# A change to a kernel

A Trainium2 kernel in Tile for eight cores. Each change is traced through the code before it is run; then its result is given, and at the end why.

## The inputs

From the reference program:

~~~python
kernel_name = 'mk_conv_preact_d2_conv_nchw192_b24503'
~~~

The reference program's inputs, by name, type and shape, before any split over the cores:

~~~text
x: bfloat16 [8, 192, 64, 64]
L0_conv_w1: bfloat16 [24, 192]
L0_conv_b1: bfloat16 [24]
L0_conv_a1: bfloat16 [1]
L0_conv_w2: bfloat16 [24, 192]
L0_conv_b2: bfloat16 [24]
L0_conv_a2: bfloat16 [1]
L0_conv_wa: bfloat16 [192, 192]
L0_conv_ba: bfloat16 [192]
L0_conv_aa: bfloat16 [1]
L1_conv_m0: bfloat16 [192, 3, 1]
L1_conv_m1: bfloat16 [192, 3, 3]
L1_conv_m2: bfloat16 [192, 3, 3]
L1_conv_m3: bfloat16 [192, 1, 3]
L1_conv_b0: bfloat16 [192, 3, 1]
L1_conv_b1: bfloat16 [192, 3, 1]
L1_conv_b2: bfloat16 [192, 3, 1]
L1_conv_b3: bfloat16 [192, 1, 1]
L1_conv_f0: bfloat16 [192, 3, 1]
L1_conv_f1: bfloat16 [192, 3, 1]
L1_conv_f2: bfloat16 [192, 3, 1]
~~~

## The kernel

This version passes the check below. Parts that the changes do not touch are left out, as marked.

~~~python
from contextlib import ExitStack
import ml_dtypes
import numpy as np
import concourse.bass as bass
from concourse import mybir
BF = mybir.dt.bfloat16
F = mybir.dt.float32
I32 = mybir.dt.int32
AF = mybir.ActivationFunctionType
ALU = mybir.AluOpType
AX = mybir.AxisListType
ENG = mybir.EngineType
NSET = 9
UNITS = [(0, k) for k in range(8)] + [(4 + i, 0) for i in range(4)] + [(t, k) for t in range(1, 4) for k in range(8)] + [(8, 7)]
NU = len(UNITS)
PACK = [(u // 3, u % 3) for u in range(33)] + [(11, 0), (11, 1), (12, 0), (12, 1)]
NPACK = 13
NDR = 6
GSC = 1.0 / (6.0 * 4096)
GN1 = (3072.0, 2560.0)
SAFE = 3600.0
def input_shard_spec():
    return {"x": (("core_a", "core_b", "hbm"), None, None, None)}
def _chan(t, r):
    c = r % 42
    if t < 4:
        return 42 * t + c
    if t < 8:
        return 168 + 6 * (t - 4) + c % 6
    return 168 + c if c < 24 else None
SEL = []
for _t in range(NSET):
    for _h in range(2):
        if any(_chan(_t, r) is not None and _chan(_t, r) // 96 == _h for r in range(42)):
            SEL.append((_t, _h))
def _consts():
    p96 = np.arange(96)
    g96 = (p96[:, None] // 6 == p96[None, :] // 6).astype(np.float32) / (6.0 * 4096)
    r = np.arange(126)
    mask = (r[:, None] % 42 == np.arange(42)[None, :]).astype(np.float32)
    big = np.zeros((128, 128 + 96 + 128 + 42 + 4 + 126 + 192), np.float32)
    big[:, 0:128] = np.eye(128, dtype=np.float32)
    big[:96, 128:224] = g96
    q = np.arange(128)
    krow = q % 32 < 24
    big[:, 224:352] = (krow[:, None] & krow[None, :] & (q[:, None] % 32 == q[None, :] % 32)) / 4096.0
    big[:126, 352:394] = mask
    for i in range(4):
        big[:, 394 + i] = (q // 32 == i) & (q % 32 < 24)
    sel = np.zeros((96, len(SEL), 126), np.float32)
    for n, (t, h) in enumerate(SEL):
        for rr in range(126):
            ch = _chan(t, rr)
            if ch is not None and ch // 96 == h:
                gbase = (ch % 96) // 6 * 6
                sel[gbase : gbase + 6, n, rr] = 1.0
    for h in range(2):
        big[:96, 524 + 96 * h : 620 + 96 * h] = g96 * GN1[h]
    big[:96, 398:524] = sel[:, 0, :] * GSC
    return big, sel.reshape(96, -1).astype(ml_dtypes.bfloat16)
def kernel(tc, ins, outs):
    nc = tc.nc
    out = outs[0]
    v, s, g, te, sy = nc.vector, nc.scalar, nc.gpsimd, nc.tensor, nc.sync
    big, sel = _consts()
    cdram = nc.inline_tensor(big, name="ktable")
    sdram = nc.inline_tensor(sel, name="kselect")
    odram = nc.inline_tensor(np.ones((1, 8192), dtype=ml_dtypes.bfloat16), name="kones")
    x = ins["x"].rearrange("b c h w -> (b c) (h w)")
    outc = out.rearrange("b c h w -> c b (h w)")
    with ExitStack() as top:
        cp = top.enter_context(tc.sbuf_pool(name="const", bufs=1))
        dp = top.enter_context(tc.tile_pool(name="dram", bufs=1, space=bass.MemoryType.DRAM))
        C = cp.tile([128, big.shape[1]], F, name="C")
        SL = cp.tile([96, len(SEL), 126], BF, name="SL")
        m3 = cp.tile([96, 2, 2, 3], BF, name="m3")
        mr = cp.tile([96, 2, 2], F, name="mr")
        wz = cp.tile([128, 512], BF, name="wz")
        v.memset(wz[:], 0.0)
        identb = cp.tile([128, 128], BF, name="identb")
        selb = cp.tile([128, 4], BF, name="selb")
        XR = cp.tile([126, 4, 4096], BF, name="XR")
        XS = cp.tile([126, 5, 512], BF, name="XS")
        x2pack = cp.tile([126, NPACK, 512], BF, name="x2pack")
        RW = cp.tile([126, NSET, 16], F, name="RW")
        WX = cp.tile([128, 2, NSET, 126], BF, name="WX")
        W1 = cp.tile([126, NSET, 126], BF, name="W1")
        W2 = cp.tile([128, NSET, 126], BF, name="W2")
        W3 = cp.tile([128, 2, NSET, 210], BF, name="W3")
        st2 = cp.tile([96, 2, 7, 6], F, name="st2")
        sa2 = cp.tile([96, 2, 2, 2], F, name="sa2")
        wk = top.enter_context(tc.sbuf_pool(name="l1w", bufs=2))
        xhs = [cp.tile([128, 512], BF, name=f"xh{i}") for i in range(3)]
        u1s = [cp.tile([128, 2, 512], BF, name=f"u1{i}") for i in range(4)]
        mv2 = cp.tile([96, 2, 2], F, name="mv2")
        me2 = cp.tile([96, 2, 2], F, name="me2")
        gm2 = cp.tile([126, NSET, 2], F, name="gm2")
        va2 = cp.tile([126, NSET], F, name="va2")
        rs2 = cp.tile([126, NSET], F, name="rs2")
        nm2 = cp.tile([126, NSET], F, name="nm2")
        sz = cp.tile([126, NSET], F, name="sz")
        bz = cp.tile([126, 2, NSET], F, name="bz")
        s.preload_act_table_set("natural_log_exp_and_others")
        x2d = dp.tile([192, 4096], BF, name="x2d")
        mhalf = cp.tile([128, NSET], F, name="mhalf")
        g.memset(mhalf[:], -0.5)
        ident = C[:, 0:128]
        g96 = C[:96, 128:224]
        kmean = C[:, 224:352]
        mask42 = C[:126, 352:394]
        with ExitStack() as att:
            ap = att.enter_context(tc.sbuf_pool(name="att", bufs=1))
            X = ap.tile([97, 2, 4096], BF, name="X")
            Q = ap.tile([128, 4096], BF, name="Q")
            K = ap.tile([128, 1024], BF, name="K")
            V = ap.tile([128, 32, 193], BF, name="V")
            def warm(dst, n):
                for _ in range(n):
                    te.matmul(dst, wz[:, 0:128], wz[:], start=True, stop=True)
            xh = x.rearrange("(h p) n -> p h n", p=96)
            w1n = ap.tile([64, 192], BF, name="w1n")
            wan = ap.tile([96, 2, 192], BF, name="wan")
            al = ap.tile([128, 3], BF, name="al")
            W = ap.tile([97, 2, 256], BF, name="W")
# ... lines 125 to 127 left out
            for k in range(4):
                eng = sy if k % 2 == 0 else s
                eng.dma_start(out=X[0:96, :, k * 1024 : (k + 1) * 1024], in_=xh[:, :, k * 1024 : (k + 1) * 1024])
            sy.dma_start(out=wan[:], in_=ins["L0_conv_wa"].rearrange("(h p) c -> p h c", p=96))
            sy.dma_start(out=C[:], in_=cdram[:, :])
            sy.dma_start(out=w1n[0:24, :], in_=ins["L0_conv_w1"][:, :])
            sy.dma_start(out=w1n[32:56, :], in_=ins["L0_conv_w2"][:, :])
            sy.dma_start(out=X[96:97, :, :].rearrange("p a b -> p (a b)"), in_=odram[:, :])
# ... lines 136 to 138 left out
            for i, nm in enumerate(("a1", "a2", "aa")):
                g.dma_start(out=al[:, i : i + 1], in_=ins["L0_conv_" + nm][:].unsqueeze(0).to_broadcast([128, 1]))
            R = ap.tile([96, 2, 43], BF, name="R")
            st1 = ap.tile([96, 2, 6, 6], F, name="st1")
            mv1 = ap.tile([96, 2, 2], F, name="mv1")
            sa1 = ap.tile([96, 3, 2], F, name="sa1")
            alf = ap.tile([128, 3], F, name="alf")
            var1 = ap.tile([96, 2], F, name="var1")
            rs1 = ap.tile([96, 2], F, name="rs1")
            nmp = ap.tile([96, 2, 2, 97], BF, name="nmp")
            nm1 = ap.tile([96, 2], F, name="nm1")
            g.memset(nmp[:], 0.0)
            NVP = 3
            sp = ap.tile([96, 2, 24], F, name="sp")
            e1 = ap.tile([96, 2, 24], F, name="e1")
            tf = ap.tile([96, 2, 9], F, name="tf")
            bb = ap.tile([96, 2, 10], F, name="bb")
            flag = ap.tile([1, 1], I32, name="flag")
            g.memset(V[:, :, 192:193], 1.0)
            sp_ = att.enter_context(tc.psum_pool(name="sps", bufs=3))
            mb = att.enter_context(tc.sbuf_pool(name="mb", bufs=2))
            with ExitStack() as pro:
                pp = pro.enter_context(tc.psum_pool(name="pro", bufs=1))
                pw = pro.enter_context(tc.sbuf_pool(name="prow", bufs=1))
                rl = pro.enter_context(tc.sbuf_pool(name="rl", bufs=3))
                jk = pw.tile([96, 1024], BF, name="jk")
                Y32 = pw.tile([128, 1024], F, name="Y32")
                Yq = pw.tile([128, 1024], BF, name="Yq")
                SQ = pw.tile([128, 2, 1024], BF, name="SQ")
                ks = pw.tile([128, 2], F, name="ks")
                km = pw.tile([128, 1], F, name="km")
                nkm = pw.tile([128, 1], F, name="nkm")
                nmx = pw.tile([128, 2], F, name="nmx")
                mx2 = pw.tile([1, 2], F, name="mx2")
                pro.enter_context(tc.manual_schedule(engines={ENG.PE, ENG.Activation, ENG.DVE, ENG.Pool}))
                scr = pp.tile([128, 512], F, name="scr", tag="scr")
                for t_ in xhs:
                    v.memset(t_[96:128], 1.0)
                warm(scr[:], 24)
                for i, (h, a, b) in enumerate(((0, 1024, 2048), (1, 1024, 2048), (1, 3584, 4096))):
                    s.activation(jk[:, 0 : b - a], X[0:96, h, a:b], AF.Identity, accum_out=sa1[:, i, 0:1])
                    s.activation(jk[:, 0 : b - a], X[0:96, h, a:b], AF.Square, accum_out=sa1[:, i, 1:2])
                for n, k in enumerate((0, 1, 4, 5, 6, 7)):
                    for h in range(2):
                        if (h, k) != (1, 7):
                            v.bn_stats(out=st1[:, h, n, :], in_=X[0:96, h, 512 * k : 512 * k + 512])
                    if k == 5:
                        v.tensor_copy(out=identb[:], in_=ident)
                        v.tensor_copy(out=selb[:], in_=C[:, 394:398])
                for h in (1, 0):
                    v.bn_aggr(out=mv1[:, h, :], in_=st1[:, h, 0 : 6 - h, :])
                v.tensor_tensor(out=var1[:], in0=mv1[:, :, 0], in1=mv1[:, :, 0], op=ALU.mult)
                v.tensor_tensor(out=mv1[:, :, 1], in0=mv1[:, :, 1], in1=var1[:], op=ALU.add)
                v.tensor_scalar(out=alf[:], in0=al[:], scalar1=-1.0, scalar2=1.0, op0=ALU.mult, op1=ALU.add)
                pts = []
                for h in range(2):
                    pt = sp_.tile([96, 256], BF, name="pt", tag="S")
                    te.transpose(pt[:, 0:64], w1n[:, 96 * h : 96 * h + 96], identb[:64, :64])
                    for n in range(2):
                        te.transpose(pt[:, 64 + 96 * n : 160 + 96 * n], wan[:, n, 96 * h : 96 * h + 96], identb[:96, :96])
                    pts.append(pt)
                warm(scr[:], 4)
                gs = pp.tile([96, 2, 2], F, name="gs", tag="small")
                te.matmul(gs[:].rearrange("p a b -> p (a b)"), g96, sa1[:, 0:2, :].rearrange("p a b -> p (a b)"), start=True, stop=False, skip_group_check=True)
                te.matmul(gs[:, 1, :], g96, sa1[:, 2, :], start=False, stop=False, skip_group_check=True)
                for h in range(2):
                    te.matmul(gs[:, h, :], C[:96, 524 + 96 * h : 620 + 96 * h], mv1[:, h, :], start=False, stop=True, skip_group_check=True)
                warm(scr[:], 7)
                v.tensor_scalar(out=nm1[:], in0=gs[:, :, 0], scalar1=-1.0, scalar2=None, op0=ALU.mult)
                v.tensor_tensor(out=var1[:], in0=nm1[:], in1=nm1[:], op=ALU.mult)
                v.tensor_tensor(out=var1[:], in0=gs[:, :, 1], in1=var1[:], op=ALU.subtract)
                v.tensor_scalar(out=var1[:], in0=var1[:], scalar1=0.0, scalar2=1e-5, op0=ALU.max, op1=ALU.add)
                g.tensor_tensor(out=rs1[:], in0=var1[:], in1=mhalf[:96, 0:2], op=ALU.pow)
                v.tensor_copy(out=nmp[:, :, 0, 96], in_=nm1[:])
                v.tensor_tensor(out=nmp[:, :, 1, 96], in0=nm1[:], in1=nmp[:, :, 0, 96], op=ALU.subtract)
                v.tensor_scalar(out=W[0:96, 0, :], in0=pts[0][:], scalar1=rs1[:, 0:1], scalar2=None, op0=ALU.mult)
                s.activation(W[0:96, 1, :], pts[1][:], AF.Identity, scale=rs1[:, 1:2])
                def qkmm(ps, d, c, h, b):
                    for a in range(4):
                        o0 = 1024 * a + 512 * b
                        te.matmul(ps[32 * a : 32 * a + 32, d, :], W[:, h, c : c + 32], X[:, h, o0 : o0 + 512], start=h == 0, stop=h == 1, skip_group_check=True)
                def qkev(ps, d, dst, **kw):
                    r = rl.tile([128, 512], F, name="r", tag="r")
                    s.activation(r[:], ps[:, d, :], AF.Relu, scale=-1.0)
                    v.scalar_tensor_tensor(out=dst, in0=r[:], scalar=alf[:, d : d + 1], in1=ps[:, d, :], op0=ALU.mult, op1=ALU.add, **kw)
                qkp = [sp_.tile([128, 2, 512], F, name="qkp", tag="S") for _ in range(2)]
                for b in range(2):
                    qkmm(qkp[b], 1, 32, 0, b)
                pbv = pp.tile([97, 256], F, name="pbv", tag="small")
                for i in range(4):
                    h, l = i // 2, i % 2
                    te.matmul(pbv[:], nmp[:, h, l, :], W[0:96, h, :], start=i == 0, stop=i == 3)
                v.tensor_copy(out=W[96:97, 1, :], in_=pbv[96:97, :])
                for b in range(2):
                    qkmm(qkp[b], 0, 0, 0, b)
                for b in range(2):
                    qkmm(qkp[b], 1, 32, 1, b)
                for b in range(2):
                    qkmm(qkp[b], 0, 0, 1, b)
                for b in range(2):
                    qkev(qkp[b], 1, Y32[:, 512 * b : 512 * b + 512], accum_out=ks[:, b : b + 1])
                for b in range(2):
                    c = slice(512 * b, 512 * b + 512)
                    qkev(qkp[b], 0, Yq[:, c])
                    if b == 0:
                        for a in range(4):
                            sy.dma_start(out=Q[32 * a : 32 * a + 32, c], in_=Yq[0:32, c])
                        pk = pp.tile([128, 2], F, name="pk", tag="small")
                        te.matmul(pk[:], kmean, ks[:], start=True, stop=True)
                        v.tensor_reduce(out=km[:], in_=pk[:], axis=AX.X, op=ALU.add)
                        v.tensor_scalar(out=nkm[:], in0=km[:], scalar1=-1.0, scalar2=None, op0=ALU.mult)
                        v.tensor_scalar(out=K[:, 0:512], in0=Y32[:, 0:512], scalar1=km[:], scalar2=None, op0=ALU.subtract)
                        s.activation(K[:, 512:1024], Y32[:, 512:1024], AF.Identity, bias=nkm[:])
                        v.tensor_tensor(out=SQ[:, 1, 0:512], in0=K[:, 0:512], in1=K[:, 0:512], op=ALU.mult)
                        s.activation(SQ[:, 1, 512:1024], K[:, 512:1024], AF.Square)
                    v.tensor_tensor(out=SQ[:, 0, c], in0=Yq[:, c], in1=Yq[:, c], op=ALU.mult)
                for b in range(4):
                    (sy if b % 2 == 0 else g).dma_start(out=Q[32 * b : 32 * b + 32, 512:1024], in_=Yq[0:32, 512:1024])
                for a in range(1, 4):
                    for b in range(4):
                        (sy if b % 2 == 0 else g).dma_start(out=Q[32 * b : 32 * b + 32, 1024 * a : 1024 * a + 1024], in_=Yq[32 * a : 32 * a + 32, :])
                def vmm(i, pool, tag):
                    pv = pool.tile([128, 2, 512], F, name="pv", tag=tag)
                    for b in range(4):
                        m = 8 * b + i
                        dst = pv[:, b // 2, 192 * (b % 2) : 192 * (b % 2) + 192]
                        for h in range(2):
                            te.matmul(dst, X[:, h, 128 * m : 128 * m + 128], W[:, h, 64:256], start=(h == 0 and b % 2 == 0), stop=h == 1, skip_group_check=True)
                    return pv
                def vout(i, pv, pool):
                    src = pv[:, :, 0:384]
                    r = pool.tile([128, 768], F, name="rv", tag="rv")
                    rv = r[:].rearrange("p (a c) -> p a c", a=2)
                    s.activation(rv, src, AF.Relu, scale=-1.0)
                    v.scalar_tensor_tensor(
                        out=V[:, 4 * i : 4 * i + 4, 0:192].rearrange("p (a b) c -> p a b c", a=2),
                        in0=rv.rearrange("p a (b c) -> p a b c", b=2), scalar=alf[:, 2:3],
                        in1=src.rearrange("p a (b c) -> p a b c", b=2), op0=ALU.mult, op1=ALU.add,
                    )
                pvs = [vmm(0, sp_, "S")]
                warm(scr[:], 2)
                pn = pp.tile([128, 2, 8, 4], F, name="pn", tag="small")
                for j in (1, 0):
                    for i in range(8):
                        te.matmul(pn[:, j, i, :], SQ[:, j, 128 * i : 128 * i + 128], selb[:], start=True, stop=True, skip_group_check=True)
                v.tensor_reduce(out=nmx[:], in_=pn[:], axis=AX.XY, op=ALU.max)
                pvs.append(vmm(1, sp_, "S"))
                vout(0, pvs[0], mb)
                pf = pp.tile([1, 2, 128], F, name="pf", tag="small")
                for n in range(2):
                    te.transpose(pf[:, n, :], nmx[:, n : n + 1], ident)
                v.tensor_reduce(out=mx2[:], in_=pf[:], axis=AX.X, op=ALU.max)
                v.tensor_scalar(out=flag[:], in0=mx2[:, 0:1], scalar1=mx2[:, 1:2], scalar2=SAFE, op0=ALU.mult, op1=ALU.is_gt)
                pvs.append(vmm(2, sp_, "S"))
                vout(1, pvs[1], mb)
                warm(scr[:], 8)
                for t_ in u1s:
                    g.memset(t_[96:128], 1.0)
                g.memset(W3[:], 0.0)
# ... lines 298 to 302 left out
            with tc.If(unsafe > 0):
                with ExitStack() as sl:
                    lp = sl.enter_context(tc.sbuf_pool(name="slow", bufs=1))
                    lq = sl.enter_context(tc.psum_pool(name="slowp", bufs=1))
                    Km = lp.tile([128, 4, 1024], BF, name="Km")
                    mcol = lp.tile([128, 1], F, name="mcol")
                    hb = lp.tile([128, 2], BF, name="hb")
                    Z = lp.tile([128, 128], BF, name="Z")
                    m8 = lp.tile([128, 8], F, name="m8")
                    for a in range(4):
                        v.tensor_scalar(out=Km[:, a, :], in0=K[:], scalar1=C[:, 394 + a : 395 + a], scalar2=None, op0=ALU.mult)
                    v.memset(Z[:], 0.0)
                    zr = Z[:].rearrange("p (a b) -> p a b", a=4)
                    with tc.For_i(0, 32) as i:
                        cols = bass.ds(i * 128, 128)
                        for j in range(8):
                            ps = lq.tile([128, 512], F, name="ps", tag=f"ps{j % 2}")
                            te.matmul(ps[:], Q[:, cols], Km[:, j // 2, 512 * (j % 2) : 512 * (j % 2) + 512], start=True, stop=True)
                            v.tensor_reduce(out=m8[:, j : j + 1], in_=ps[:], axis=AX.X, op=ALU.max)
                        v.tensor_reduce(out=mcol[:], in_=m8[:], axis=AX.X, op=ALU.max, negate=True)
                        v.tensor_copy(out=hb[:, 0:1], in_=mcol[:])
                        v.tensor_tensor(out=hb[:, 1:2], in0=mcol[:], in1=hb[:, 0:1], op=ALU.subtract)
                        v.tensor_copy(out=zr[:, :, 24:26], in_=hb[:].unsqueeze(1).to_broadcast([128, 4, 2]))
                        pt = lq.tile([128, 128], F, name="pt", tag="ps0")
                        te.matmul(pt[:], Z[:], identb[:], start=True, stop=True)
                        v.tensor_tensor(out=Q[:, cols], in0=pt[:], in1=Q[:, cols], op=ALU.add)
            with ExitStack() as loop:
                accp = loop.enter_context(tc.psum_pool(name="accp", bufs=1))
                pbuf = loop.enter_context(tc.sbuf_pool(name="pbuf", bufs=6))
                nbatch = 64
                Pt = {}
                acc = {}
                ON = {}
                def qk(b):
                    nb = b // 8
                    St = [sp_.tile([128, 2, 512], F, name="S", tag="S") for _ in range(2)]
                    for i in range(4):
                        te.matmul(
                            St[i // 2][:, i % 2, :],
                            K[32 * i : 32 * i + 32, 128 * (b % 8) : 128 * (b % 8) + 128],
                            Q[32 * i : 32 * i + 32, 512 * nb : 512 * nb + 512],
                            start=True, stop=True,
                        )
                    for i in range(2):
                        P = pbuf.tile([128, 2, 512], BF, name="P", tag="P")
                        s.activation(P[:], St[i][:], AF.Exp)
                        Pt[b, i] = P
                def pvm(b):
                    nb, m0 = b // 8, (b % 8) * 4
                    if m0 == 0:
                        acc[nb] = [accp.tile([128, 512], F, name=f"acc{i}", tag=f"acc{i}") for i in range(2)]
                        ON[nb] = mb.tile([128, 4, 192], BF, name="on")
                    for pr in range(2):
                        for i in range(4):
                            m = m0 + i
                            for n in range(2):
                                te.matmul(
                                    acc[nb][pr][:, 193 * n : 193 * n + 193],
                                    Pt[b, i // 2][:, i % 2, 256 * pr + 128 * n : 256 * pr + 128 * n + 128],
# ... lines 362 to 364 left out
                        if b % 8 == 7:
                            rec = mb.tile([128, 2], F, name="rec", tag=f"rec{pr}")
# ... lines 367 to 373 left out
                def tr(nb, prs=(0, 1)):
                    T = sp_.tile([128, 2, 512], F, name="T", tag="S")
# ... lines 376 to 387 left out
                    for h in range(2):
                        v.scalar_tensor_tensor(out=sls[h], in0=T[0:96, h, c0:c1], scalar=1.0, in1=sls[h], op0=ALU.mult, op1=ALU.add, accum_out=sa2[:, h, prs[0], 0:1])
                        jk2 = mb.tile([96, 256], BF, name="jk2")
                        s.activation(jk2[:], sls[h], AF.Square, accum_out=sa2[:, h, prs[0], 1:2])
                def spread(nb):
                    cols = slice(512 * nb, 512 * nb + 512)
                    sy.dma_start(out=x2d[:, cols].rearrange("(h p) n -> p h n", p=96), in_=X[0:96, :, cols])
                    for j in range(3):
                        sy.dma_start(out=XR[42 * j : 42 * j + 42, :, cols], in_=x2d[0:168, cols].rearrange("(t p) n -> p t n", p=42))
                        if nb < 7:
                            r0 = 42 * j + 6 * nb
                            sy.dma_start(out=XS[r0 : r0 + 6, 0:4, :], in_=x2d[168:192, cols].rearrange("(t p) n -> p t n", p=6))
                        else:
                            sy.dma_start(out=XS[42 * j : 42 * j + 24, 4, :], in_=x2d[168:192, cols])
                TB = ap.tile([96, 2, 3, 16], F, name="TB")
                BT = ap.tile([96, 2, 10], F, name="BT")
                BH = ap.tile([96, 2, 20], BF, name="BH")
                tab = dp.tile([192, 3, 16], F, name="tab")
                btab = dp.tile([20, 192], BF, name="btab")
                def pload():
                    col = 0
                    with nc.allow_non_contiguous_dma(reason="small parameter rows"):
                        for nm, wd in (("m0", 3), ("m1", 9), ("m2", 9), ("m3", 3), ("f0", 3), ("f1", 3), ("f2", 3), ("b0", 3), ("b1", 3), ("b2", 3), ("b3", 1)):
                            sy.dma_start(out=R[:, :, col : col + wd], in_=ins["L1_conv_" + nm].rearrange("(h p) a b -> p h (a b)", p=96))
                            col += wd
                    sy.dma_start(out=SL[:].rearrange("p a b -> p (a b)"), in_=sdram[:, :])
                def trans():
                    v.scalar_tensor_tensor(out=e1[:], in0=R[:, :, 0:24], scalar=-1.0, in1=R[:, :, 0:24], op0=ALU.mult, op1=ALU.min)
                    v.tensor_scalar(out=tf[:], in0=R[:, :, 24:33], scalar1=40.0, scalar2=-40.0, op0=ALU.min, op1=ALU.max)
                    s.activation(e1[:], e1[:], AF.Exp)
                    s.activation(tf[:], tf[:], AF.Exp, scale=2.0)
                    s.activation(e1[:], e1[:], AF.Ln, bias=1.0)
                def params():
# ... lines 421 to 425 left out
                    tmp = ap.tile([96, 2, 3, 3], F, name="tmp")
                    r3 = ap.tile([96, 2, 3], F, name="r3")
                    r1 = ap.tile([96, 2, 1], F, name="r1")
                    s0 = sp[:, :, 0:3]
                    b0, b1, b2, b3 = bb[:, :, 0:3], bb[:, :, 3:6], bb[:, :, 6:9], bb[:, :, 9:10]
                    def tt(o_, a, b, op):
                        v.tensor_tensor(out=o_, in0=a, in1=b, op=op)
                    bc = lambda a: a.unsqueeze(1).to_broadcast([96, 3, 3])
                    bj = lambda a: a.unsqueeze(2).to_broadcast([96, 3, 3])
                    for h in range(2):
# ... lines 436 to 445 left out
                        v.tensor_scalar(out=BT[:, h, 0:3], in0=r3[:, h], scalar1=-0.5, scalar2=None, op0=ALU.mult)
                        v.tensor_scalar(out=BT[:, h, 3:6], in0=r3[:, h], scalar1=0.5, scalar2=None, op0=ALU.mult)
                        tt(u_, M1, bc(b0[:, h]), ALU.mult)
                        v.tensor_reduce(out=r3[:, h], in_=u_, axis=AX.X, op=ALU.add)
                        tt(t_[:, :, 14], r3[:, h], b1[:, h], ALU.add)
                        tt(u_, M2, bc(t_[:, :, 14]), ALU.mult)
                        v.tensor_reduce(out=r3[:, h], in_=u_, axis=AX.X, op=ALU.add)
                        tt(BT[:, h, 6:9], r3[:, h], b2[:, h], ALU.add)
                        v.tensor_copy(out=t_[:, :, 15], in_=tf[:, h, 3:6])
                        tt(u_, M2t, bc(M3), ALU.mult)
                        v.tensor_reduce(out=t_[:, :, 9], in_=u_, axis=AX.X, op=ALU.add)
                        tt(t_[:, :, 10], M3, tf[:, h, 6:9], ALU.mult)
                        tt(r3[:, h], M3, BT[:, h, 6:9], ALU.mult)
                        v.tensor_reduce(out=r1[:, h], in_=r3[:, h], axis=AX.X, op=ALU.add)
                        tt(BT[:, h, 9:10], r1[:, h], b3[:, h], ALU.add)
                        v.tensor_copy(out=t_[:, :, 11], in_=s0[:, h])
                        v.scalar_tensor_tensor(out=t_[:, :, 12], in0=s0[:, h], scalar=-0.5, in1=b0[:, h], op0=ALU.mult, op1=ALU.add)
                        v.scalar_tensor_tensor(out=t_[:, :, 13], in0=s0[:, h], scalar=0.5, in1=b0[:, h], op0=ALU.mult, op1=ALU.add)
                    v.tensor_copy(out=BH[:, :, 0:10], in_=BT[:])
                    v.tensor_tensor(out=BH[:, :, 10:20], in0=BT[:], in1=BH[:, :, 0:10], op=ALU.subtract)
                    sy.dma_start(out=tab[:].rearrange("(h p) i c -> p h i c", p=96), in_=TB[:])
                    for j in range(3):
# ... lines 468 to 474 left out
                def biases():
                    T = sp_.tile([20, 2, 1024], BF, name="TB2", tag="S")
                    for h in range(2):
                        te.transpose(T[:, h, 0:96], BH[:, h, :], identb[:96, :96])
                    bs = ap.tile([20, 2, 96], BF, name="bs")
                    v.tensor_copy(out=bs[:], in_=T[:, :, 0:96])
                    sy.dma_start(out=btab[:, :], in_=bs[:].rearrange("p a b -> p (a b)"))
                    bv = btab[:, :].rearrange("(l k) c -> l k c", l=2)
                    with nc.allow_non_contiguous_dma(reason="small bias rows"):
                        for k in range(10):
                            if k < 6:
                                dst, c0 = WX[126:128, k // 3], 42 * (k % 3)
                            elif k < 9:
                                dst, c0 = W2[126:128], 42 * (k - 6)
                            else:
                                dst, c0 = W3[126:128, 0], 84
                            sy.dma_start(out=dst[:, 0:4, c0 : c0 + 42], in_=bv[:, k, 0:168].rearrange("l (t c) -> l t c", t=4))
                            for i in range(4):
                                sy.dma_start(
                                    out=dst[:, 4 + i, c0 : c0 + 42].rearrange("l (k c) -> l k c", k=7),
                                    in_=bv[:, k, 168 + 6 * i : 174 + 6 * i].unsqueeze(1).to_broadcast([2, 7, 6]),
                                )
                            sy.dma_start(out=dst[:, 8, c0 : c0 + 24], in_=bv[:, k, 168:192])
                def weights():
                    mk = mask42.unsqueeze(1).to_broadcast([126, NSET, 42])
                    col = lambda c: RW[:, :, c : c + 1].to_broadcast([126, NSET, 42])
                    for i in range(3):
                        c0 = 42 * i
                        for sd in range(2):
                            g.tensor_tensor(out=WX[0:126, sd, :, c0 : c0 + 42], in0=mk, in1=col(i), op=ALU.mult)
                        g.tensor_tensor(out=W1[:, :, c0 : c0 + 42], in0=mk, in1=col(3 + i), op=ALU.mult)
                        g.tensor_tensor(out=W2[0:126, :, c0 : c0 + 42], in0=mk, in1=col(6 + i), op=ALU.mult)
                    for i in range(2):
                        g.tensor_tensor(out=W3[0:126, i, :, 84:126], in0=mk, in1=col(9 + i), op=ALU.mult)
                with tc.manual_schedule(engines={ENG.PE, ENG.Activation, ENG.DVE, ENG.Pool}):
                    LAG = 1
                    for b in range(nbatch + LAG):
                        if b == 0:
                            vout(2, pvs[2], mb)
                        if b < nbatch:
                            qk(b)
                        if b + NVP < 8:
                            vout(b + NVP, vmm(b + NVP, sp_, "S"), mb)
                        if b == 3:
                            pload()
# ... lines 520 to 543 left out
                    scr = sp_.tile([128, 2, 512], F, name="scr", tag="S")
                    warm(scr[:, 0, :], 7)
                    spread(7)
        with ExitStack() as l1:
            wf = l1.enter_context(tc.sbuf_pool(name="l1f", bufs=2))
            p1 = l1.enter_context(tc.psum_pool(name="p1", bufs=2))
            p2 = l1.enter_context(tc.psum_pool(name="p2", bufs=1))
            p3 = l1.enter_context(tc.psum_pool(name="p3", bufs=1))
            def gn2mm0():
                gs2 = p2.tile([126, 2], F, name="gs2", tag="P2")
                te.matmul(gs2[:], C[:96, 398:524], me2[:, 0, :], start=True, stop=True)
                v.tensor_copy(out=gm2[:, 0, :], in_=gs2[:])
            def gn2split():
                v.tensor_copy(out=m3[:, :, :, 0], in_=me2[:])
                v.tensor_tensor(out=mr[:], in0=me2[:], in1=m3[:, :, :, 0], op=ALU.subtract)
                v.tensor_copy(out=m3[:, :, :, 1], in_=mr[:])
                v.tensor_tensor(out=m3[:, :, :, 2], in0=mr[:], in1=m3[:, :, :, 1], op=ALU.subtract)
            def gn2mm():
                gs2 = p3.tile([126, NSET, 6], F, name="gs2", tag="P3")
                for n, (t, h) in enumerate(SEL):
                    if t > 0:
                        same = [i for i, (t_, _) in enumerate(SEL) if t_ == t]
                        te.matmul(gs2[:, t, :], SL[:, n, :], m3[:, h].rearrange("p a b -> p (a b)"), start=n == same[0], stop=n == same[-1], skip_group_check=True)
                v.tensor_reduce(out=gm2[:, 1:NSET, :], in_=gs2[:, 1:NSET, :].rearrange("p t (a b) -> p t a b", a=2), axis=AX.X, op=ALU.add)
                v.tensor_scalar(out=gm2[:, 1:NSET, :], in0=gm2[:, 1:NSET, :], scalar1=GSC, scalar2=None, op0=ALU.mult)
            def gn2(a, b):
                v.tensor_tensor(out=va2[:, a:b], in0=gm2[:, a:b, 0], in1=gm2[:, a:b, 0], op=ALU.mult)
                v.tensor_tensor(out=va2[:, a:b], in0=gm2[:, a:b, 1], in1=va2[:, a:b], op=ALU.subtract)
                v.tensor_scalar(out=va2[:, a:b], in0=va2[:, a:b], scalar1=0.0, scalar2=1e-5, op0=ALU.max, op1=ALU.add)
                g.tensor_tensor(out=rs2[:, a:b], in0=va2[:, a:b], in1=mhalf[:126, a:b], op=ALU.pow)
            def gn2b(a, b):
                v.scalar_tensor_tensor(out=nm2[:, a:b], in0=gm2[:, a:b, 0], scalar=-1.0, in1=rs2[:, a:b], op0=ALU.mult, op1=ALU.mult)
                v.tensor_tensor(out=sz[:, a:b], in0=RW[:, a:b, 11], in1=rs2[:, a:b], op=ALU.mult)
                for i in range(2):
                    v.tensor_tensor(out=bz[:, i, a:b], in0=RW[:, a:b, 11], in1=nm2[:, a:b], op=ALU.mult)
                for i in range(2):
                    v.tensor_tensor(out=bz[:, i, a:b], in0=bz[:, i, a:b], in1=RW[:, a:b, 12 + i], op=ALU.add)
# ... lines 581 to 591 left out
            recv = [
                dp.tile([8, 126, 512], BF, name=f"recv{p}") if p < NDR else wf.tile([126, 8, 512], BF, name=f"recv{p}", bufs=1)
# ... lines 594 to 597 left out
            def f0(u):
                t, k = UNITS[u]
                xs = XR[:, t, 512 * k : 512 * k + 512] if t < 4 else XS[:, t - 4, :]
                z = wk.tile([126, 2, 512], F, name="z", tag="z")
                for i in range(2):
                    e = v if u <= 1 and i == 1 else g
                    e.tensor_scalar(out=z[:, i, :], in0=xs, scalar1=sz[:, t : t + 1], scalar2=bz[:, i, t : t + 1], op0=ALU.mult, op1=ALU.add)
                v.tensor_scalar(out=xhs[u % 3][0:126, :], in0=xs, scalar1=rs2[:, t : t + 1], scalar2=nm2[:, t : t + 1], op0=ALU.mult, op1=ALU.add)
                ZZ[u] = z
            def f1(u):
                t = UNITS[u][0]
                T0[u] = wk.tile([126, 2, 512], BF, name="T0", tag="T0")
                s.activation(T0[u][:], ZZ[u][:], AF.Tanh)
                P1[u] = p1.tile([126, 2, 512], F, name="P1", tag="P1")
                for i in range(2):
                    te.matmul(P1[u][:, i, :], WX[:, i, t, :], xhs[u % 3][:], start=True, stop=False)
                for i in range(2):
                    te.matmul(P1[u][:, i, :], W1[:, t, :], T0[u][:, i, :], start=False, stop=True)
            def f2a(u):
                t = UNITS[u][0]
                T1[u] = wk.tile([126, 2, 512], BF, name="T1", tag="T1")
                s.activation(T1[u][:], P1[u][:], AF.Tanh, bias=RW[:, t, 14:15])
            def f2b(u):
                t = UNITS[u][0]
                v.scalar_tensor_tensor(out=u1s[u % 4][0:126], in0=T1[u][:], scalar=RW[:, t, 15:16], in1=P1[u][:], op0=ALU.mult, op1=ALU.add)
                P2[u] = p2.tile([126, 2, 512], F, name="P2", tag="P2")
                for i in range(2):
                    te.matmul(P2[u][:, i, :], W2[:, t, :], u1s[u % 4][:, i, :], start=True, stop=True)
            def f3a(u):
                T2[u] = wk.tile([126, 2, 512], BF, name="T2", tag="T2")
                s.activation(T2[u][:], P2[u][:], AF.Tanh)
            def f3u(u):
                t = UNITS[u][0]
                p, a = PACK[u]
                if a == 0:
                    pool, tag = (p1, "P1") if p == NPACK - 1 else (p3, "P3")
                    P3[p] = pool.tile([126, 2, 512], F, name="P3", tag=tag)
                c0 = 84 - 42 * a
                for i in range(2):
                    te.matmul(P3[p][:, i, :], W3[:, 0, t, c0 : c0 + 126], u1s[u % 4][:, i, :], start=a == 0, stop=False, skip_group_check=True)
            def f3b(u):
                t = UNITS[u][0]
                p, a = PACK[u]
                if u != NU - 2:
                    f3u(u)
                last = bool(packed(u))
                c0 = 84 - 42 * a
                for i in range(2):
                    te.matmul(P3[p][:, i, :], W3[0:126, 1, t, c0 : c0 + 126], T2[u][:, i, :], start=False, stop=last, skip_group_check=True)
            def packed(u):
                return [PACK[u][0]] if 0 <= u < NU and (u == NU - 1 or PACK[u + 1][0] != PACK[u][0]) else []
            def rows(p):
                return {NPACK - 1: 66, NPACK - 2: 84}.get(p, 126)
            def f4a(p):
                n = rows(p)
                ps = P3[p]
                lo = wf.tile([126, 512], F, name="lo", tag="lo")
                su = wf.tile([126, 2, 512], F, name="su", tag="su")
                if p == NPACK - 1:
                    s.copy(out=lo[:n], in_=ps[:n, 0, :])
                else:
                    v.tensor_copy(out=lo[:n], in_=ps[:n, 0, :])
                v.scalar_tensor_tensor(out=su[:n, 0, :], in0=ps[:n, 1, :], scalar=-1.0, in1=lo[:n], op0=ALU.mult, op1=ALU.min)
                v.scalar_tensor_tensor(out=su[:n, 1, :], in0=lo[:n], scalar=-1.0, in1=ps[:n, 1, :], op0=ALU.mult, op1=ALU.min)
                FF[p] = su
            def f4s(p):
                n = rows(p)
                sg = wf.tile([126, 2, 512], F, name="sg", tag="sg")
                d = wf.tile([126, 512], F, name="d", tag="d")
                s.activation(sg[:n], FF[p][:n], AF.Sigmoid)
                FF[p] = sg, d
                if p < NPACK - 2:
                    f4d(p)
            def f4d(p):
                n = rows(p)
                sg, d = FF[p]
                e = v if p >= NPACK - 2 else g
                e.tensor_tensor(out=d[:n], in0=sg[:n, 1, :], in1=sg[:n, 0, :], op=ALU.subtract)
                FF[p] = d
            def f4b(p):
# ... lines 678 to 680 left out
                o = wf.tile([126, 512], BF, name="o", tag="o")
# ... lines 682 to 705 left out
            with tc.manual_schedule(engines={ENG.PE, ENG.Activation, ENG.DVE}):
                scr = p1.tile([128, 2, 512], F, name="scr", tag="P1")
# ... lines 708 to 755 left out
~~~

## The check

Each version is built for the chip and then run in the instruction-level simulator with its race detector on. The run must end, and the outputs must be finite and agree with the reference within bounds. A version can fail by a data race, a semaphore race, a deadlock, NaN or inf, wrong values, a read of memory that it has not written, or a refusal by the build. The simulator fills memory that was never written with NaN and refuses most reads of bytes that still belong to an earlier tile. Tile gives a tile its slot at its first write; tiles of one tag take their slots in the order in which the code first writes them, while other ready work may be reordered; a deadlock over slots is found when the kernel is built.

## Change 1, to the kernel above

~~~diff
--- before.py
+++ after.py
@@ -65,6 +65,7 @@
     big, sel = _consts()
     cdram = nc.inline_tensor(big, name="ktable")
     sdram = nc.inline_tensor(sel, name="kselect")
+    idram = nc.inline_tensor(big[:, np.r_[0:128, 394:398]].astype(ml_dtypes.bfloat16), name="kident")
     odram = nc.inline_tensor(np.ones((1, 8192), dtype=ml_dtypes.bfloat16), name="kones")
     x = ins["x"].rearrange("b c h w -> (b c) (h w)")
     outc = out.rearrange("b c h w -> c b (h w)")
@@ -77,8 +78,8 @@
         mr = cp.tile([96, 2, 2], F, name="mr")
         wz = cp.tile([128, 512], BF, name="wz")
         v.memset(wz[:], 0.0)
-        identb = cp.tile([128, 128], BF, name="identb")
-        selb = cp.tile([128, 4], BF, name="selb")
+        IB = cp.tile([128, 132], BF, name="IB")
+        identb, selb = IB[:, 0:128], IB[:, 128:132]
         XR = cp.tile([126, 4, 4096], BF, name="XR")
         XS = cp.tile([126, 5, 512], BF, name="XS")
         x2pack = cp.tile([126, NPACK, 512], BF, name="x2pack")
@@ -129,7 +130,8 @@
                 eng = sy if k % 2 == 0 else s
                 eng.dma_start(out=X[0:96, :, k * 1024 : (k + 1) * 1024], in_=xh[:, :, k * 1024 : (k + 1) * 1024])
             sy.dma_start(out=wan[:], in_=ins["L0_conv_wa"].rearrange("(h p) c -> p h c", p=96))
-            sy.dma_start(out=C[:], in_=cdram[:, :])
+            sy.dma_start(out=IB[:], in_=idram[:, :])
+            s.dma_start(out=C[:], in_=cdram[:, :])
             sy.dma_start(out=w1n[0:24, :], in_=ins["L0_conv_w1"][:, :])
             sy.dma_start(out=w1n[32:56, :], in_=ins["L0_conv_w2"][:, :])
             sy.dma_start(out=X[96:97, :, :].rearrange("p a b -> p (a b)"), in_=odram[:, :])
@@ -148,7 +150,7 @@
             nmp = ap.tile([96, 2, 2, 97], BF, name="nmp")
             nm1 = ap.tile([96, 2], F, name="nm1")
             g.memset(nmp[:], 0.0)
-            NVP = 3
+            NVP = 4
             sp = ap.tile([96, 2, 24], F, name="sp")
             e1 = ap.tile([96, 2, 24], F, name="e1")
             tf = ap.tile([96, 2, 9], F, name="tf")
@@ -160,7 +162,7 @@
             with ExitStack() as pro:
                 pp = pro.enter_context(tc.psum_pool(name="pro", bufs=1))
                 pw = pro.enter_context(tc.sbuf_pool(name="prow", bufs=1))
-                rl = pro.enter_context(tc.sbuf_pool(name="rl", bufs=3))
+                rl = pro.enter_context(tc.sbuf_pool(name="rl", bufs=1))
                 jk = pw.tile([96, 1024], BF, name="jk")
                 Y32 = pw.tile([128, 1024], F, name="Y32")
                 Yq = pw.tile([128, 1024], BF, name="Yq")
@@ -182,14 +184,11 @@
                     for h in range(2):
                         if (h, k) != (1, 7):
                             v.bn_stats(out=st1[:, h, n, :], in_=X[0:96, h, 512 * k : 512 * k + 512])
-                    if k == 5:
-                        v.tensor_copy(out=identb[:], in_=ident)
-                        v.tensor_copy(out=selb[:], in_=C[:, 394:398])
                 for h in (1, 0):
                     v.bn_aggr(out=mv1[:, h, :], in_=st1[:, h, 0 : 6 - h, :])
                 v.tensor_tensor(out=var1[:], in0=mv1[:, :, 0], in1=mv1[:, :, 0], op=ALU.mult)
                 v.tensor_tensor(out=mv1[:, :, 1], in0=mv1[:, :, 1], in1=var1[:], op=ALU.add)
-                v.tensor_scalar(out=alf[:], in0=al[:], scalar1=-1.0, scalar2=1.0, op0=ALU.mult, op1=ALU.add)
+                g.tensor_scalar(out=alf[:], in0=al[:], scalar1=-1.0, scalar2=1.0, op0=ALU.mult, op1=ALU.add)
                 pts = []
                 for h in range(2):
                     pt = sp_.tile([96, 256], BF, name="pt", tag="S")
@@ -197,10 +196,11 @@
                     for n in range(2):
                         te.transpose(pt[:, 64 + 96 * n : 160 + 96 * n], wan[:, n, 96 * h : 96 * h + 96], identb[:96, :96])
                     pts.append(pt)
-                warm(scr[:], 4)
+                warm(scr[:], 6)
                 gs = pp.tile([96, 2, 2], F, name="gs", tag="small")
                 te.matmul(gs[:].rearrange("p a b -> p (a b)"), g96, sa1[:, 0:2, :].rearrange("p a b -> p (a b)"), start=True, stop=False, skip_group_check=True)
                 te.matmul(gs[:, 1, :], g96, sa1[:, 2, :], start=False, stop=False, skip_group_check=True)
+                warm(scr[:], 2)
                 for h in range(2):
                     te.matmul(gs[:, h, :], C[:96, 524 + 96 * h : 620 + 96 * h], mv1[:, h, :], start=False, stop=True, skip_group_check=True)
                 warm(scr[:], 7)
@@ -217,46 +217,6 @@
                     for a in range(4):
                         o0 = 1024 * a + 512 * b
                         te.matmul(ps[32 * a : 32 * a + 32, d, :], W[:, h, c : c + 32], X[:, h, o0 : o0 + 512], start=h == 0, stop=h == 1, skip_group_check=True)
-                def qkev(ps, d, dst, **kw):
-                    r = rl.tile([128, 512], F, name="r", tag="r")
-                    s.activation(r[:], ps[:, d, :], AF.Relu, scale=-1.0)
-                    v.scalar_tensor_tensor(out=dst, in0=r[:], scalar=alf[:, d : d + 1], in1=ps[:, d, :], op0=ALU.mult, op1=ALU.add, **kw)
-                qkp = [sp_.tile([128, 2, 512], F, name="qkp", tag="S") for _ in range(2)]
-                for b in range(2):
-                    qkmm(qkp[b], 1, 32, 0, b)
-                pbv = pp.tile([97, 256], F, name="pbv", tag="small")
-                for i in range(4):
-                    h, l = i // 2, i % 2
-                    te.matmul(pbv[:], nmp[:, h, l, :], W[0:96, h, :], start=i == 0, stop=i == 3)
-                v.tensor_copy(out=W[96:97, 1, :], in_=pbv[96:97, :])
-                for b in range(2):
-                    qkmm(qkp[b], 0, 0, 0, b)
-                for b in range(2):
-                    qkmm(qkp[b], 1, 32, 1, b)
-                for b in range(2):
-                    qkmm(qkp[b], 0, 0, 1, b)
-                for b in range(2):
-                    qkev(qkp[b], 1, Y32[:, 512 * b : 512 * b + 512], accum_out=ks[:, b : b + 1])
-                for b in range(2):
-                    c = slice(512 * b, 512 * b + 512)
-                    qkev(qkp[b], 0, Yq[:, c])
-                    if b == 0:
-                        for a in range(4):
-                            sy.dma_start(out=Q[32 * a : 32 * a + 32, c], in_=Yq[0:32, c])
-                        pk = pp.tile([128, 2], F, name="pk", tag="small")
-                        te.matmul(pk[:], kmean, ks[:], start=True, stop=True)
-                        v.tensor_reduce(out=km[:], in_=pk[:], axis=AX.X, op=ALU.add)
-                        v.tensor_scalar(out=nkm[:], in0=km[:], scalar1=-1.0, scalar2=None, op0=ALU.mult)
-                        v.tensor_scalar(out=K[:, 0:512], in0=Y32[:, 0:512], scalar1=km[:], scalar2=None, op0=ALU.subtract)
-                        s.activation(K[:, 512:1024], Y32[:, 512:1024], AF.Identity, bias=nkm[:])
-                        v.tensor_tensor(out=SQ[:, 1, 0:512], in0=K[:, 0:512], in1=K[:, 0:512], op=ALU.mult)
-                        s.activation(SQ[:, 1, 512:1024], K[:, 512:1024], AF.Square)
-                    v.tensor_tensor(out=SQ[:, 0, c], in0=Yq[:, c], in1=Yq[:, c], op=ALU.mult)
-                for b in range(4):
-                    (sy if b % 2 == 0 else g).dma_start(out=Q[32 * b : 32 * b + 32, 512:1024], in_=Yq[0:32, 512:1024])
-                for a in range(1, 4):
-                    for b in range(4):
-                        (sy if b % 2 == 0 else g).dma_start(out=Q[32 * b : 32 * b + 32, 1024 * a : 1024 * a + 1024], in_=Yq[32 * a : 32 * a + 32, :])
                 def vmm(i, pool, tag):
                     pv = pool.tile([128, 2, 512], F, name="pv", tag=tag)
                     for b in range(4):
@@ -275,23 +235,80 @@
                         in0=rv.rearrange("p a (b c) -> p a b c", b=2), scalar=alf[:, 2:3],
                         in1=src.rearrange("p a (b c) -> p a b c", b=2), op0=ALU.mult, op1=ALU.add,
                     )
+                US = {}
+                def vst(i, pv):
+                    src = pv[:, :, 0:384]
+                    US[i] = [mb.tile([128, 768], F, name="us", tag=f"us{n}", bufs=3) for n in range(2)]
+                    s.activation(US[i][0][:].rearrange("p (a c) -> p a c", a=2), src, AF.Relu, scale=-1.0)
+                    s.copy(out=US[i][1][:].rearrange("p (a c) -> p a c", a=2), in_=src)
+                def vfin(i):
+                    r, u = US[i]
+                    v.scalar_tensor_tensor(
+                        out=V[:, 4 * i : 4 * i + 4, 0:192], in0=r[:].rearrange("p (a c) -> p a c", a=4), scalar=alf[:, 2:3],
+                        in1=u[:].rearrange("p (a c) -> p a c", a=4), op0=ALU.mult, op1=ALU.add,
+                    )
+                rr = [[rl.tile([128, 512], F, name="r", tag=f"r{b}{d}") for d in range(2)] for b in range(2)]
+                def qkrelu(b, d):
+                    s.activation(rr[b][d][:], qkp[b][:, d, :], AF.Relu, scale=-1.0)
+                def qkstt(b, d, dst, **kw):
+                    v.scalar_tensor_tensor(out=dst, in0=rr[b][d][:], scalar=alf[:, d : d + 1], in1=qkp[b][:, d, :], op0=ALU.mult, op1=ALU.add, **kw)
+                qkp = [sp_.tile([128, 2, 512], F, name="qkp", tag="S") for _ in range(2)]
+                pbv = pp.tile([97, 256], F, name="pbv", tag="small")
+                for i in range(4):
+                    h, l = i // 2, i % 2
+                    te.matmul(pbv[:], nmp[:, h, l, :], W[0:96, h, :], start=i == 0, stop=i == 3)
+                v.tensor_copy(out=W[96:97, 1, 0:64], in_=pbv[96:97, 0:64])
+                v.tensor_copy(out=W[96:97, 1, 64:256], in_=pbv[96:97, 64:256])
+                for d in (1, 0):
+                    for b in range(2):
+                        qkmm(qkp[b], d, 32 * d, 0, b)
+                for d in (1, 0):
+                    for b in range(2):
+                        qkmm(qkp[b], d, 32 * d, 1, b)
+                for b in range(2):
+                    qkrelu(b, 1)
+                    qkstt(b, 1, Y32[:, 512 * b : 512 * b + 512], accum_out=ks[:, b : b + 1])
+                for b in range(2):
+                    qkrelu(b, 0)
+                ch = [slice(512 * b, 512 * b + 512) for b in range(2)]
+                qkstt(0, 0, Yq[:, ch[0]])
+                for a in range(4):
+                    sy.dma_start(out=Q[32 * a : 32 * a + 32, ch[0]], in_=Yq[0:32, ch[0]])
+                g.tensor_tensor(out=SQ[:, 0, ch[0]], in0=Yq[:, ch[0]], in1=Yq[:, ch[0]], op=ALU.mult)
                 pvs = [vmm(0, sp_, "S")]
                 warm(scr[:], 2)
+                pk = pp.tile([128, 2], F, name="pk", tag="small")
+                te.matmul(pk[:], kmean, ks[:], start=True, stop=True)
+                v.tensor_reduce(out=km[:], in_=pk[:], axis=AX.X, op=ALU.add)
+                v.tensor_scalar(out=nkm[:], in0=km[:], scalar1=-1.0, scalar2=None, op0=ALU.mult)
+                s.activation(SQ[:, 1, :], Y32[:], AF.Square, bias=nkm[:])
+                v.tensor_scalar(out=K[:], in0=Y32[:], scalar1=km[:], scalar2=None, op0=ALU.subtract)
+                qkstt(1, 0, Yq[:, ch[1]])
+                v.tensor_tensor(out=SQ[:, 0, ch[1]], in0=Yq[:, ch[1]], in1=Yq[:, ch[1]], op=ALU.mult)
+                for b in range(4):
+                    (sy if b % 2 == 0 else g).dma_start(out=Q[32 * b : 32 * b + 32, ch[1]], in_=Yq[0:32, ch[1]])
+                for a in range(1, 4):
+                    for b in range(4):
+                        (sy if b % 2 == 0 else g).dma_start(out=Q[32 * b : 32 * b + 32, 1024 * a : 1024 * a + 1024], in_=Yq[32 * a : 32 * a + 32, :])
+                pvs.append(vmm(1, sp_, "S"))
                 pn = pp.tile([128, 2, 8, 4], F, name="pn", tag="small")
                 for j in (1, 0):
                     for i in range(8):
                         te.matmul(pn[:, j, i, :], SQ[:, j, 128 * i : 128 * i + 128], selb[:], start=True, stop=True, skip_group_check=True)
                 v.tensor_reduce(out=nmx[:], in_=pn[:], axis=AX.XY, op=ALU.max)
-                pvs.append(vmm(1, sp_, "S"))
-                vout(0, pvs[0], mb)
                 pf = pp.tile([1, 2, 128], F, name="pf", tag="small")
                 for n in range(2):
                     te.transpose(pf[:, n, :], nmx[:, n : n + 1], ident)
                 v.tensor_reduce(out=mx2[:], in_=pf[:], axis=AX.X, op=ALU.max)
                 v.tensor_scalar(out=flag[:], in0=mx2[:, 0:1], scalar1=mx2[:, 1:2], scalar2=SAFE, op0=ALU.mult, op1=ALU.is_gt)
+                vout(0, pvs[0], mb)
                 pvs.append(vmm(2, sp_, "S"))
-                vout(1, pvs[1], mb)
-                warm(scr[:], 8)
+                vst(1, pvs[1])
+                vst(2, pvs[2])
+                vfin(1)
+                pvs.append(vmm(3, sp_, "S"))
+                vst(3, pvs[3])
+                warm(scr[:], 4)
                 for t_ in u1s:
                     g.memset(t_[96:128], 1.0)
                 g.memset(W3[:], 0.0)
@@ -510,7 +527,8 @@
                     LAG = 1
                     for b in range(nbatch + LAG):
                         if b == 0:
-                            vout(2, pvs[2], mb)
+                            vfin(2)
+                            vfin(3)
                         if b < nbatch:
                             qk(b)
                         if b + NVP < 8:
~~~

### Trace

1. The diff in order.
 - `idram`: a new inline DRAM table [128,132] bf16, taken from `big` columns 0:128 and 394:398.
 - `IB` replaces the tiles `identb` and `selb`; both names become slices of it.
 - `IB` is loaded by `sy`, and the `C` load moves from `sy` to `s`.
 - `NVP` goes from 3 to 4.
 - `rl` goes from bufs=3 with one tag to bufs=1 with four tags `r{b}{d}`.
 - The two DVE copies that filled `identb`/`selb` are removed; `alf` moves from DVE to Pool.
 - Warm counts change, and `warm(scr[:], 2)` is put inside the `gs` group.
 - The old qk block goes. New: `vst`/`vfin` with tags `us0`/`us1` (bufs=3), `qkrelu`/`qkstt`, and a new order of qkp, pbv, pk, pv, pn and pf.
 - Loop head: `vfin(2)` and `vfin(3)` replace `vout(2, ...)`.

2. `idram`. `np.r_[0:128, 394:398]` gives 132 indices; columns 0:128 are the identity and 394:398 the four row-group masks. Every value is 0 or 1, so the bf16 cast is exact. The shape matches `IB` [128,132]. numpy may return this fancy-indexed array column-major, and `astype` keeps that layout. Whether `inline_tensor` takes the logical order is not printed; the logical array is correct, so this is kept only as a residual doubt.

3. Who writes `identb`/`selb` before their first read? `sy.dma_start(out=IB[:], ...)` writes all 128 rows and 132 columns. The first reader is `te.transpose(pt[:, 0:64], w1n..., identb[:64, :64])`, later in code, on the same tile, so Tile adds the DMA wait. Slicing a slice is legal here: `dst = WX[126:128, k // 3]` is later indexed as `dst[:, 0:4, ...]`. `selb` starts 256 bytes in, which is aligned for bf16. The removed copies carried the wait on `C`; the remaining readers of `C` (among them `g96`, `kmean`, `ident`, `C[:96, 524...]`) read tile `C` itself and get their own wait on the ACT-issued DMA.

4. `alf` on Pool: input `al` and output `alf` are both SBUF, so the rule in the Trainium skill's PSUM page that GpSimd cannot touch PSUM is respected. The `al` DMAs are issued from `g` earlier. DVE readers come later and receive a cross-engine wait. The new `g.tensor_tensor(out=SQ[:, 0, ch[0]], ...)` also has SBUF operands only. It waits on `qkstt(0, 0, ...)`, which stands before it.

5. Does the inserted warm break the `gs` accumulation? `scr` has tag "scr" and `gs` tag "small": different banks. A start flag clears bits only in its own bank, by the PSUM page of the Trainium skill. The first `gs` matmul starts over all four columns, and the later ones accumulate. Unbroken.

6. PSUM banks and slots. "S" tiles of [128,2,512] F take 4096 bytes, two banks; three slots make six, plus scr and small: eight. First writes under tag S, in order:
 - pt0 slot0, pt1 slot1, qkp0 slot2.
 - qkp1 slot0: needs pt0, read by the `W[0:96, 0, :]` tensor_scalar, earlier.
 - pv0 slot1: needs pt1, read by the `W[0:96, 1, :]` activation, earlier.
 - pv1 slot2: needs qkp0, whose last read is `qkstt(0, 0, ...)`, earlier.
 - pv2 slot0: needs qkp1, whose last read is `qkstt(1, 0, ...)`, placed before `vmm(1)`.
 - pv3 slot1: needs pv0, read in `vout(0, ...)`, earlier.
 - loop b=0: S slot2 needs pv1 (`vst(1)`), S slot0 needs pv2 (`vst(2)`), vmm(4) slot1 needs pv3 (`vst(3)`).
 Every release precedes its claimant in code order, so the fixed order on PE, ACT, DVE and Pool forms no cycle.

7. Tag "small", one slot: gs is last read by the second `var1` line; pbv by its two copies; pk by the `km` reduce; pn by the `nmx` reduce; pf by the `mx2` reduce. Each reader precedes the next tile's first write.

8. qk arithmetic. `qkmm(qkp[b], d, 32 * d, h, b)`: d=1 uses columns 32:64, d=0 columns 0:32, as before. h=0 starts, h=1 accumulates; each (quadrant a, bank d) holds one group over all 512 columns, so interleaving d=1 with d=0 clears nothing of the other. Row 96 of `W[:, 1]` must be ready for h=1: the copies 0:64 and 64:256 cover all 256 columns and come first. `W[96, 0]` is set, if anywhere, in left-out lines, which the diff does not touch.

9. ACT reading qkp[b] bank 0 while DVE reads bank 1: different banks. On the same bank, `qkstt` depends on `rr[b][d]`, written by the relu that read that bank, so the two are ordered. The four `rr` tiles have separate tags and one use each; bufs=1 suffices.

10. K and SQ. `ks` columns 0 and 1 are written by the two accum outputs before pk. `K = Y32 - km` over 1024 columns gives the same values as the two old halves. `SQ[:, 1, :]` now squares the fp32 difference rather than bf16 K; it feeds only the norm bound compared with SAFE, a rounding-level change. SQ[:, 0] is covered by ch0 on Pool and ch1 on DVE before the pn matmuls. The Q DMAs for ch0 follow `qkstt(0, 0)`; the rest follow `qkstt(1, 0)`. Together they fill all 4096 columns in each row group.

11. V layout. `vst` writes [2,384] into 768 columns; `vfin` reads [4,192] with index 2a+b, where `vmm` puts block b at (b//2, b%2). This matches `V[:, 4 * i : 4 * i + 4, 0:192]`. The formula relu(-x)*(1-alpha)+x is the same as in `vout`.

12. Coverage with NVP=4: `vout(0)`, `vfin(1)`, `vfin(2)`, `vfin(3)`; b=0..3 then give vout 4, 5, 6, 7, and b=4 gives 8, not below 8. Each of the eight groups is written once. With LAG=1, group 4 is written at b=0, well before batch 4 uses it. `us0`/`us1` have three allocations each (i=1,2,3) in three buffers, so none waits. The `US` tiles live in `mb`, which outlives `pro` and the If, so `vfin(2)` and `vfin(3)` in the loop read live bytes.

13. SBUF growth is 18432 bytes in `mb` and 2048 in `pro`. Estimate from printed tiles: const about 87.1 KB, `wk` 20.5 KB, `ap` about 44 KB, `mb` about 28.7 KB. With `prow` plus `rl` (about 20.5 KB) this comes to about 201,000 bytes; with `pbuf` 12,288 it is lower. The usable size is about 208 KiB in the Trainium skill's SBUF page. About 12 KB remain, so no refusal on space is visible.

14. Weighing. The riskiest new access is `vfin(2)`/`vfin(3)` reading staged tiles after the If, closed by `bufs=3` in the longer-lived `mb`; next is the `vmm(1)` slot, closed by `qkstt(0, 0, ...)` standing earlier. Residual doubts are the memory layout of the `idram` array and the space estimate. No traced step yields a fault; the forecast is a pass.

Verdict before the run: it passes the check (chance of passing: 85 in 100).

### Result

The version passed the check.

## Why change 1 passed

A near version read memory that it had not written, or went out of bounds:

~~~text
concourse.bass_interp.WorkerFailure: Worker process crashed during simulation: 1 (exit code 1), 2 (exit code 1), 3 (exit code 1), 4 (exit code 1), 5 (exit code 1), 6 (exit code 1), 7 (exit code 1), 8 (exit code 1)
Worker 1 raised RuntimeError: Attempt to read data for sbuf tensor V_144 (id: 41) accessed memory that's partially uninitialized
(The other workers' errors are in this exception's `raised`, and on stderr.)
~~~

From that version to this one:

~~~diff
--- before.py
+++ after.py
@@ -527,4 +527,7 @@
                     LAG = 1
                     for b in range(nbatch + LAG):
+                        if b == 0:
+                            vfin(2)
+                            vfin(3)
                         if b < nbatch:
                             qk(b)
~~~

The easiest place to break is the coverage of `V` once `vout(2, pvs[2], mb)` is gone. With `NVP = 4` the loop's `vout(b + NVP, ...)` writes only groups 4 to 7. Groups 0 and 1 come from `vout(0, pvs[0], mb)` and `vfin(1)`. For groups 2 and 3 `vst` fills only `us0` and `us1`; the two calls at `if b == 0:`, `vfin(2)` and `vfin(3)`, are the sole writers of `V[:, 8:16, 0:192]`.

The near version lacks exactly those calls. `V[:, 8:16, :]` then holds only the ones column from `g.memset(V[:, :, 192:193], 1.0)`, which fits "accessed memory that's partially uninitialized" on `V_144`. The message gives no index. Likely the first bad read is in `pvm` at batch 2, where `m0` is 8; the reading line is left out.

In the kernel before the change, `vout(2, ...)` at `b == 0` wrote group 2, and `vout(b + NVP, ...)` with `NVP = 3` wrote group 3 in that same trip.

The calls stand before `qk(b)` in the first pass, so before any `pvm`, which reads the `Pt` tiles that `qk` makes. Their source is safe because `US` sits in `mb`, with `bufs=3` for three allocations per tag. The deciding rule, a write before every read, comes from the check and the message.

On a chip. No chip run of this version is shown, and a pass in the simulator leaves that open.

The trace in hindsight. The forecast was right. Step 12 decided it: it counted `vout(0)`, `vfin(1)` to `vfin(3)` and groups 4 to 7, eight in all, and the near run fails where two of those are taken out. Step 14 put the risk in the lifetime of the `us` tiles; the near run turns on the presence of the calls, which step 12 had covered. Recounted: 18432 bytes growth in `mb`, 2048 in `rl`, ten pairs in `SEL`, about 87.1 KB of constants. The pass settles the doubts of steps 2 and 13, the layout of `idram` and the space. Step 8 left row 96 of `W[:, 0]` to lines that are not printed, and step 12's batch use rests on the partly left-out `pvm`.

To carry over. When a change splits an evacuation into a staging half and a finishing half and raises a loop's start offset, list for each index of the destination the call that writes it before the first read.
